# A change to a kernel

A Trainium2 kernel in Tile for eight cores. Each change is traced through the code before it is run; then its result is given, and at the end why.

## The inputs

From the reference program:

~~~python
kernel_name = 'mk_decoder_postln_d1_seqx_r8_6158b8'
~~~

The reference program's inputs, by name, type and shape, before any split over the cores:

~~~text
x: bfloat16 [32, 64, 128]
ctx_1024: bfloat16 [32, 64, 128]
L0_attn_in_proj_w: bfloat16 [384, 128]
L0_attn_in_proj_b: bfloat16 [384]
L0_attn_out_proj_w: bfloat16 [128, 128]
L0_attn_out_proj_b: bfloat16 [128]
L0_xattn_Wq: bfloat16 [128, 128]
L0_xattn_bq: bfloat16 [128]
L0_xattn_Wk: bfloat16 [128, 128]
L0_xattn_bk: bfloat16 [128]
L0_xattn_Wv: bfloat16 [128, 128]
L0_xattn_bv: bfloat16 [128]
L0_xattn_Wo: bfloat16 [128, 128]
L0_xattn_bo: bfloat16 [128]
L0_ffn_sW1: bfloat16 [1, 128, 512]
L0_ffn_sb1: bfloat16 [1, 512]
L0_ffn_sW2: bfloat16 [1, 512, 128]
L0_ffn_sb2: bfloat16 [1, 128]
L0_ffn_rW1: bfloat16 [15, 128, 256]
L0_ffn_rb1: bfloat16 [15, 256]
L0_ffn_rW2: bfloat16 [15, 256, 128]
L0_ffn_rb2: bfloat16 [15, 128]
L0_ffn_gW: bfloat16 [128, 15]
L0_ffn_gb: bfloat16 [15]
~~~

## The kernel

This version passes the check below.

~~~python
from concourse import mybir
import numpy as np
import ml_dtypes
AF = mybir.ActivationFunctionType
ALU = mybir.AluOpType
AX = mybir.AxisListType
BF = mybir.dt.bfloat16
F32 = mybir.dt.float32
EPS = 1e-5
def input_shard_spec():
    ax = ("core_a", "core_b", "hbm")
    return {"x": (None, ax, None), "ctx_1024": (ax, None, None)}
def _consts():
    p = np.arange(128)
    ident = np.eye(128)
    maskq = ((p[:, None] % 32) // 8 == np.arange(4)[None, :]).astype(np.float64)
    sel = np.zeros((128, 8, 32))
    for g in range(4):
        for b in range(8):
            sel[32 * g + b, b, :] = -1.0
    res = np.eye(128)
    res[0:127, 127] = -1.0
    res[127, :] = 0.0
    parts = [ident, maskq, -ident, sel.reshape(128, 256), res, 2.0 * res]
    return np.concatenate(parts, axis=1).astype(ml_dtypes.bfloat16)
def kernel(tc, ins, outs):
    with tc.manual_schedule():
        _body(tc, ins, outs)
def _body(tc, ins, outs):
    nc = tc.nc
    out = outs[0]
    V, A, G, SP = nc.vector, nc.scalar, nc.gpsimd, nc.sync
    def mm(o, l, r, start=True, stop=True, tp=None):
        return nc.tensor.matmul(o, lhsT=l, rhs=r, start=start, stop=stop, skip_group_check=True, tile_position=tp)
    T = nc.tensor.transpose
    cd = nc.inline_tensor(_consts(), name="kconsts")
    with tc.sbuf_pool(name="sb", bufs=1) as pool, tc.psum_pool(name="ps", bufs=1) as pp:
        def sb(name, shape, dt=BF):
            return pool.tile(shape, dt, name=name)
        def ps(name, shape, bank, dt=F32):
            return pp.tile(shape, dt, name=name, offset=2048 * bank)
        xs = [sb(f"xs{t}", [128, 128]) for t in range(2)]
        xv = ins["x"].rearrange("s (t b) e -> t b s e", t=2)
        ct = sb("ct", [128, 516])
        ws = sb("ws", [128, 2, 128])
        wv = sb("wv", [128, 128])
        inb = sb("inb", [1, 384])
        cs = sb("cs", [128, 2, 128])
        wos = sb("wos", [128, 128])
        wx = sb("wx", [128, 2, 128])
        NW = 512 + 3840
        W = sb("W", [128, NW + 144])
        Wb = sb("Wb", [128, NW + 144])
        bxt = sb("bxt", [16, 4, 32])
        bv = sb("bv", [1, 128])
        wop = sb("wop", [128, 2, 8, 128])
        vxb = sb("vxb", [128, 2, 16, 2, 32])
        res = sb("res", [128, 2, 128])
        ob = sb("ob", [1, 128])
        rb2 = sb("rb2", [15, 128])
        w2s = sb("w2s", [128, 4, 128])
        w2r = sb("w2r", [128, 15, 2, 128])
        G.dma_start(out=xs[1][:], in_=xv[1])
        G.dma_start(out=inb[:], in_=ins["L0_attn_in_proj_b"][:].unsqueeze(0))
        wsv = ins["L0_attn_in_proj_w"].rearrange("(k p) i -> p k i", p=128)
        G.dma_start(out=bv[:], in_=ins["L0_xattn_bv"][:].unsqueeze(0))
        SP.dma_start(out=ct[:, 0:132], in_=cd[:, 0:132])
        A.dma_start(out=ws[:, 0:2], in_=wsv[:, 0:2])
        SP.dma_start(out=xs[0][:], in_=xv[0])
        A.preload_act_table_set("natural_log_exp_and_others")
        SP.dma_start(out=wv[:], in_=wsv[:, 2])
        SP.dma_start(out=cs[:], in_=ins["ctx_1024"].rearrange("n t e -> (n t) e").rearrange("(t p) e -> p t e", p=128))
        SP.dma_start(out=wos[:], in_=ins["L0_attn_out_proj_w"][:, :])
        SP.dma_start(out=ct[:, 132:516], in_=cd[:, 132:516])
        for i, k in ((1, "v"), (0, "k")):
            SP.dma_start(out=wx[:, i, :], in_=ins["L0_xattn_W" + k][:, :])
        SP.dma_start(out=W[0:127, NW + 16:NW + 144], in_=ins["L0_xattn_Wq"][0:127, :])
        SP.dma_start(out=Wb[0:127, NW + 16:NW + 144], in_=ins["L0_xattn_Wq"][127:128, :].to_broadcast([127, 128]))
        SP.dma_start(out=W[0:127, 0:512], in_=ins["L0_ffn_sW1"][0, 0:127, :])
        SP.dma_start(out=Wb[0:127, 0:512], in_=ins["L0_ffn_sW1"][0, 127:128, :].to_broadcast([127, 512]))
        def load_w1(e0, e1):
            c = slice(512 + 256 * e0, 512 + 256 * e1)
            n = e1 - e0
            SP.dma_start(out=W[0:127, c].rearrange("d (e f) -> d e f", e=n),
                         in_=ins["L0_ffn_rW1"][e0:e1, 0:127, :].rearrange("e d f -> d e f"))
            SP.dma_start(out=Wb[0:127, c].rearrange("d (e f) -> d e f", e=n),
                         in_=ins["L0_ffn_rW1"][e0:e1, 127:128, :].rearrange("e d f -> d e f").to_broadcast([127, n, 256]))
        load_w1(0, 7)
        ones = sb("ones", [1, 256])
        V.memset(ones[:], 1.0)
        epst = sb("epst", [128, 1], F32)
        V.memset(epst[:], EPS)
        mhalf = sb("mhalf", [128, 1], F32)
        V.memset(mhalf[:], -0.5)
        nm = sb("nm", [128, 4, 32])
        V.memset(nm[:], 0.0)
        vX = sb("vX", [128, 2, 4, 4, 4, 9])
        G.memset(vX[:].rearrange("p a q h b c -> p (a q h b c)"), 0.0)
        x1n = sb("x1n", [128, 2, 128])
        V.memset(x1n[:, :, 127:128], 1.0)
        x2n = [sb(f"x2n{p}", [128, 128]) for p in range(2)]
        for p in range(2):
            V.memset(x2n[p][:, 127:128], 1.0)
        V.memset(bxt[:], 0.0)
        wqp = sb("wqp", [128, 16, 32])
        G.memset(wqp[:], 0.0)
        for b4 in range(4):
            G.memset(vX[32 * b4:32 * b4 + 32, :, :, :, b4, 8:9].rearrange("p a q h c -> p (a q h) c"), 1.0)
        G.memset(wop[:], 0.0)
        V.memset(vxb[:], 0.0)
        G.dma_start(out=ob[:], in_=ins["L0_attn_out_proj_b"][:].unsqueeze(0))
        G.dma_start(out=W[127:128, NW + 16:NW + 144], in_=ins["L0_xattn_bq"][:].unsqueeze(0))
        G.dma_start(out=Wb[127:128, NW + 16:NW + 144], in_=cd[127:128, 516:644])
        G.dma_start(out=bxt[:, :, 0:8], in_=ins["L0_xattn_bk"].rearrange("(c d) -> c d", d=8).unsqueeze(1).to_broadcast([16, 4, 8]))
        G.dma_start(out=res[0:127], in_=cd[0:127, 516:772].rearrange("p (a c) -> p a c", a=2))
        G.dma_start(out=res[127:128, 0, :], in_=ins["L0_xattn_bo"][:].unsqueeze(0))
        G.dma_start(out=res[127:128, 1, :], in_=ins["L0_ffn_sb2"][:, :])
        wo2 = ins["L0_xattn_Wo"].rearrange("(g c d) e -> g d c e", g=2, c=8)
        for g in range(2):
            for n2 in range(2):
                r = 64 * g + 32 * n2
                G.dma_start(out=wop[r:r + 8, n2, :, :], in_=wo2[g])
        G.dma_start(out=W[0:127, NW:NW + 15], in_=ins["L0_ffn_gW"][0:127, :])
        G.dma_start(out=Wb[0:127, NW:NW + 15], in_=ins["L0_ffn_gW"][127:128, :].to_broadcast([127, 15]))
        G.dma_start(out=W[127:128, NW:NW + 15], in_=ins["L0_ffn_gb"][:].unsqueeze(0))
        G.dma_start(out=W[127:128, 0:512], in_=ins["L0_ffn_sb1"][:, :])
        G.dma_start(out=W[127:128, 512:NW], in_=ins["L0_ffn_rb1"].rearrange("e f -> (e f)").unsqueeze(0))
        G.dma_start(out=rb2[:], in_=ins["L0_ffn_rb2"][:, :])
        def warm(n, bank):
            wt = ps(f"warm{len(warms)}", [128, 512], bank)
            warms.append(wt)
            for _ in range(n):
                mm(wt[:], ident, ct[:, 0:512])
        warms = []
        def fold(a, b):
            V.tensor_tensor(W[0:127, a:b], W[0:127, a:b], Wb[0:127, a:b], ALU.subtract)
        ident = ct[:, 0:128]
        maskq = ct[:, 128:132]
        negi = ct[:, 132:260]
        sel = ct[:, 260:516]
        xT = sb("xT", [128, 256])
        pwT = ps("pwT", [128, 2, 128], 5, BF)
        for k in range(2):
            T(pwT[:, k, :], ws[:, k, :], ident)
        for t in (1, 0):
            pxT = ps(f"pxT{t}", [128, 128], 4 if t == 0 else 2, BF)
            T(pxT[:], xs[t][:], ident)
            V.tensor_copy(xT[:, 128 * t:128 * t + 128], pxT[:])
        pQ = [ps(f"pQ{k}", [128, 256], 6 - 3 * k) for k in range(2)]
        for k in range(2):
            mm(pQ[k][:], inb[:, 0:128], ones[:], stop=False)
        maskf = sb("maskf", [128, 4], F32)
        V.tensor_copy(maskf[:], maskq)
        wT = sb("wT", [128, 3, 128])
        A.copy(wT[:, 0:2], pwT[:])
        pK = ps("pK", [128, 256], 7)
        pV = ps("pV", [128, 2, 128], 4)
        for t_, c in ((pQ[0], 0), (pQ[1], 0), (pK, 1)):
            mm(t_[:], wT[:, c, :], xT[:], start=(c == 1))
        pwV = ps("pwV", [128, 128], 5, BF)
        T(pwV[:], wv[:], ident)
        kT = sb("kT", [128, 8, 32])
        qbd = sb("qbd", [128, 8, 4, 32])
        pQv = [t_[:].rearrange("p (b s) -> p b s", b=8) for t_ in pQ]
        qv = V.tensor_tensor(qbd[:, :, 0:2].rearrange("p b h s -> p h b s"),
                             pQv[0].unsqueeze(1).to_broadcast([128, 2, 8, 32]),
                             maskq[:, 0:2].unsqueeze(2).unsqueeze(3).to_broadcast([128, 2, 8, 32]), ALU.mult)
        for h in (2, 3):
            qa = A.activation(qbd[:, :, h], pQv[1], AF.Copy, scale=maskf[:, h:h + 1])
            tc.declare_no_dep(qa.ins, qv.ins, reason="disjoint heads")
        V.tensor_copy(kT[:].rearrange("p b s -> p (b s)"), pK[:])
        V.tensor_copy(wT[:, 2], pwV[:])
        S1a = ps("S1a", [128, 4, 512], 0)
        for hq in range(4):
            r = slice(32 * hq, 32 * hq + 32)
            for b in range(8):
                mm(S1a[:, hq, 32 * b:32 * b + 32], qbd[r, b].rearrange("p h s -> p (h s)"), kT[r, b, :], tp=(32 * hq, 0))
        for bh in range(2):
            mm(pV[:, bh, :], ones[:, 0:128], inb[:, 256:384], start=(bh == 0), stop=False)
        for bh in range(2):
            mm(pV[:, bh, :], xT[:, 128 * bh:128 * bh + 128], wT[:, 2, :], start=False)
        for a in range(2):
            V.tensor_reduce(nm[:, 2 * a:2 * a + 2, 0:8],
                            S1a[:, 2 * a:2 * a + 2, 0:256].rearrange("p q (b k) -> p q b k", k=32), AX.X, ALU.max)
        pcT = ps("pcT", [128, 256], 7, BF)
        for t in range(2):
            T(pcT[:, 128 * t:128 * t + 128], cs[:, t, :], ident)
        cT = sb("cT", [128, 256])
        V.tensor_copy(cT[:], pcT[:])
        wop_perm = sb("wosp", [128, 4, 4, 8])
        V.tensor_copy(wop_perm[:], wos[:].rearrange("o (hq h d) -> o h hq d", hq=4, h=4))
        for b4 in range(4):
            r = slice(32 * b4, 32 * b4 + 32)
            A.copy(vX[r, :, :, :, b4, 0:8].rearrange("p a q h d -> p (a q h) d"), pV[r].rearrange("p a (g d) -> p (a g) d", d=8))
        pnT = ps("pnT", [128, 128], 5, BF)
        T(pnT[:], nm[:].rearrange("p q b -> p (q b)"), ident)
        nmT = sb("nmT", [128, 128])
        V.tensor_copy(nmT[:], pnT[:])
        S1b = S1a[:, :, 256:512]
        for hq in range(4):
            r = slice(32 * hq, 32 * hq + 32)
            for bh in range(2):
                for b4 in range(4):
                    b = 4 * bh + b4
                    mm(S1b[32 * b4:32 * b4 + 32, hq, 128 * bh:128 * bh + 128], kT[r, b, :],
                       qbd[r, b].rearrange("p h s -> p (h s)"), start=(bh == 0), stop=False, tp=(32 * hq, 32 * b4))
        pT = sb("pT", [128, 4, 256])
        for hq in range(4):
            r = slice(32 * hq, 32 * hq + 32)
            for bh in range(2):
                mm(S1b[:, hq, 128 * bh:128 * bh + 128], sel[r, 128 * bh:128 * bh + 128], nmT[r, :],
                   start=False, tp=(32 * hq, 0))
        poW = ps("poW", [128, 128], 5, BF)
        T(poW[:], wop_perm[:].rearrange("o h q d -> o (h q d)"), ident)
        owT = sb("owT", [128, 128])
        V.tensor_copy(owT[:], poW[:])
        pVr = ps("pVr", [128, 2, 128], 6)
        for p in range(2):
            mm(pVr[:, p, :], cT[:, 128 * p:128 * p + 128], wx[:, 1, :], start=(p == 0), stop=False)
            mm(pVr[:, p, :], ones[:, 0:128], bv[:], start=False)
        vr = sb("vr", [128, 2, 128])
        V.tensor_copy(vr[:], pVr[:])
        vd = nc.dram_tensor("vscratch", [256, 128], BF)
        SP.dma_start(out=vd[:, :].rearrange("(p t) e -> t p e", p=2), in_=vr[:])
        vd4 = vd[:, :].rearrange("(p n h r) (c d) -> p n r c h d", p=2, n=2, h=16, c=16)
        load_w1(7, 15)
        for p in range(2):
            for n2 in range(2):
                for r4 in range(4):
                    SP.dma_start(out=vxb[64 * n2 + r4:64 * n2 + 64:4, p, :, n2, 0:8], in_=vd4[p, n2, r4])
        SP.dma_start(out=w2s[:], in_=ins["L0_ffn_sW2"][0].rearrange("(p k) d -> p k d", k=4))
        SP.dma_start(out=w2r[:], in_=ins["L0_ffn_rW2"].rearrange("e (p j) d -> p e j d", j=2))
        for a in range(2):
            A.activation(pT[:, 2 * a:2 * a + 2, :], S1a[:, 2 * a:2 * a + 2, 256:512], AF.Exp, scale=8.0 ** -0.5)
        V.tensor_tensor(wqp[:, :, 0:8], W[:, NW + 16:NW + 144].rearrange("e (c d) -> e c d", d=8),
                        Wb[:, NW + 16:NW + 144].rearrange("e (c d) -> e c d", d=8), ALU.subtract)
        A1 = ps("A1", [128, 2, 4, 4, 9], 6)
        for hq in range(4):
            for bh in range(2):
                for h in range(4):
                    mm(A1[32 * h:32 * h + 32, bh, hq], pT[:, hq, 128 * bh + 32 * h:128 * bh + 32 * h + 32],
                       vX[:, bh, hq, h], tp=(0, 32 * h))
        pY = [ps(f"pY{t}", [128, 128], 4 + t) for t in range(2)]
        for t in range(2):
            mm(pY[t][:], xT[:, 128 * t:128 * t + 128], ident, stop=False)
            mm(pY[t][:], ones[:, 0:128], ob[:], start=False, stop=False)
        rc = sb("rc", [128, 2, 4, 4], F32)
        V.reciprocal(rc[:], A1[:, :, :, :, 8])
        om = sb("om", [128, 2, 4, 4, 8])
        oT = sb("oT", [128, 2, 128])
        for t in range(2):
            V.tensor_tensor(om[:, t].rearrange("p b q d -> p q b d"), A1[:, t, :, :, 0:8],
                            rc[:, t].unsqueeze(3).to_broadcast([128, 4, 4, 8]), ALU.mult)
        for t in range(2):
            V.transpose(oT[:, t, :], om[:, t].rearrange("p b q d -> p (b q d)"))
            mm(pY[t][:], oT[:, t, :], owT[:], start=False)
        def heads8(pt, wsrc, src, m=8):
            for c in range(16):
                for j in range(4):
                    mm(pt[32 * j:32 * j + m, c, :], wsrc[:, m * c:m * c + m], src(j),
                       start=(m == 32 and c % 8 == 0), tp=(0, 32 * j))
        cTv = cT[:].rearrange("e (n hh j r) -> e n hh j r", n=4, hh=4, j=4)
        csrc = lambda j: cTv[:, :, :, j, :].rearrange("e n hh r -> e (n hh) r")
        pKx = ps("pKx", [128, 16, 64], 2)
        for k in range(2):
            mm(pKx[:, 8 * k:8 * k + 8, :], bxt[:].rearrange("c j d -> c (j d)"),
               ct[0:16, 8 * k:8 * k + 8].unsqueeze(2).to_broadcast([16, 8, 64]), stop=False)
        heads8(pKx, wx[:, 0], csrc)
        st = sb("l1s", [128, 2, 6], F32)
        mv = sb("l1m", [128, 2, 2], F32)
        rs = sb("l1r", [128, 2], F32)
        for t in range(2):
            V.bn_stats(st[:, t, :], pY[t][:])
            V.bn_aggr(mv[:, t, :], st[:, t, :])
            A.activation(rs[:, t:t + 1], mv[:, t, 1:2], AF.Ln, bias=epst[:])
            A.activation(rs[:, t:t + 1], rs[:, t:t + 1], AF.Exp, scale=-0.5)
        x1s = sb("x1s", [128, 256])
        x1sv = x1s[:].rearrange("e (s b) -> e b s", b=8)
        px1 = [ps(f"px1{t}", [128, 128], 7 * t, BF) for t in range(2)]
        for t in range(2):
            V.tensor_scalar(x1n[:, t, 0:127], pY[t][:, 0:127], mv[:, t, 0:1], rs[:, t:t + 1], ALU.subtract, ALU.mult)
            T(px1[t][:], x1n[:, t, :], ident)
            cp = A.copy if t == 0 else V.tensor_copy
            cp(x1sv[:, 4 * t:4 * t + 4, :], px1[t][:].rearrange("e (b s) -> e b s", b=4))
        x1r = sb("x1r", [128, 8, 32])
        with tc.collective(replica_groups=[list(range(8))], shared_outs=[x1r[:]], sems=1) as cc:
            cc.remote_dma_broadcast_einops(x1r[:], x1s[:], remote_sem=cc.sems[0], rearrange="R p (S c) -> S p R c")
            cc.wait_inc(cc.sems[0], 16, acquire=[x1r[:]])
        warm(3, 6)
        def pm(t):
            return t.rearrange("p c (g r) -> p c g r", r=4)
        kx = sb("kx", [128, 16, 16, 4])
        qx = sb("qx", [128, 16, 16, 4])
        A.copy(kx[:].rearrange("p g c r -> p c g r"), pm(pKx[:]))
        fold(0, 2304)
        fold(2304, NW + 15)
        x1tok = sb("x1tok", [128, 4, 8, 8])
        G.tensor_copy(x1tok[:], x1r[:].rearrange("e R (n b) -> e n R b", n=4))
        x1v = x1r[:].rearrange("e (hh jl) (n jh r) -> e hh jl n jh r", jl=2, n=4, jh=2)
        pQx = ps("pQx", [128, 16, 64], 4)
        heads8(pQx, wqp[:].rearrange("e c d -> e (c d)"),
               lambda j: x1v[:, :, j // 2, :, j % 2, :].rearrange("e hh n r -> e n hh r"), m=32)
        warm(1, 6)
        qd = qx[:].rearrange("p g c r -> p c g r")
        A.copy(qd[:, :, 0:8], pm(pQx[:])[:, :, 0:8])
        A.copy(qd[:, :, 8:16], pm(pQx[:])[:, :, 8:16])
        kxv = kx[:].rearrange("p (n hh) c r -> p n hh (c r)", n=4)
        qxv = qx[:].rearrange("p (n hh) c r -> p n hh (c r)", n=4)
        S2 = [ps(f"S2{p}", [128, 4, 512], 4 * p) for p in range(2)]
        S2v = [S2[p][:, :, 0:256].rearrange("p j (h t) -> p j h t", h=4) for p in range(2)]
        E = [sb(f"E{p}", [128, 4, 4, 64]) for p in range(2)]
        En = [sb(f"En{p}", [128, 4, 4, 64]) for p in range(2)]
        mx = sb("mx", [128, 2, 64])
        rcx = sb("rcx", [128, 2, 64])
        for p in range(2):
            if p == 1:
                warm(1, 6)
            for n2 in range(2):
                n = 2 * p + n2
                for hh in range(4):
                    for j in range(4):
                        r = slice(32 * j, 32 * j + 8)
                        mm(S2v[p][64 * n2:64 * n2 + 64, j, hh, :], kxv[r, n, hh], qxv[r, n, hh],
                           start=(hh == 0), stop=False, tp=(32 * j, 64 * n2))
        for p in range(2):
            V.tensor_reduce(mx[:, p, :], S2v[p].rearrange("p j h t -> p t j h"), AX.XY, ALU.max)
            for j in range(4):
                mm(S2v[p][:, j], negi, mx[:, p, :].unsqueeze(1).to_broadcast([128, 4, 64]), start=False)
            A.activation(E[p][:].rearrange("p j h t -> p j (h t)"), S2[p][:, :, 0:256], AF.Exp, scale=128.0 ** -0.5)
        for p in range(2):
            pD = ps(f"pD{p}", [128, 64], 4 * p)
            for i in range(16):
                mm(pD[:], ident, E[p][:, i // 4, i % 4, :], start=(i == 0), stop=(i == 15))
            with nc.allow_low_precision(reason="softmax weights are bf16"):
                V.reciprocal(rcx[:, p, :], pD[:])
            V.tensor_tensor(En[p][:], E[p][:], rcx[:, p, :].unsqueeze(1).unsqueeze(1).to_broadcast([128, 4, 4, 64]), ALU.mult)
        obx = sb("obx", [128, 2, 8, 16, 4])
        A2 = [[ps(f"A2{p}{k}", [128, 8, 32], 4 * p + 1 + k) for k in range(2)] for p in range(2)]
        py = [ps(f"py{p}", [128, 128], 4 * p + 3) for p in range(2)]
        for p in range(2):
            for h in range(16):
                for g in range(2):
                    mm(A2[p][h // 8][64 * g:64 * g + 64, h % 8, :], vxb[:, p, h].rearrange("q n d -> q (n d)"),
                       En[p][:, h % 4, h // 4, 32 * g:32 * g + 32], tp=(0, 64 * g))
            mm(py[p][:], x1tok[:, 2 * p:2 * p + 2].rearrange("e n R b -> e (n R b)"), res[:, 0, :], stop=False)
            for k, eng in ((0, A.copy), (1, V.tensor_copy if p else A.copy)):
                eng(obx[:, p, :, 8 * k:8 * k + 8].rearrange("q c h r -> q h c r"),
                    A2[p][k][:].rearrange("q h (c r) -> q h c r", c=8))
        mvs = {}
        def ln_stats(name, y, act=False):
            s_ = sb(name + "s", [128, 6], F32)
            m_ = sb(name + "m", [128, 2], F32)
            r_ = sb(name + "r", [128, 1], F32)
            V.bn_stats(s_[:], y)
            V.bn_aggr(m_[:], s_[:])
            if act:
                A.activation(r_[:], m_[:, 1:2], AF.Ln, bias=epst[:])
                A.activation(r_[:], r_[:], AF.Exp, scale=-0.5)
                mvs[name] = (m_, r_)
                return
            G.tensor_scalar(r_[:], m_[:, 1:2], EPS, None, ALU.add)
            G.tensor_tensor(r_[:], r_[:], mhalf[:], ALU.pow)
            mvs[name] = (m_, r_)
        def ln_apply(name, dst, y):
            m_, r_ = mvs[name]
            V.tensor_scalar(dst, y, m_[:, 0:1], r_[:], ALU.subtract, ALU.mult)
        for p in range(2):
            for c in range(8):
                for n2 in range(2):
                    mm(py[p][64 * n2:64 * n2 + 64, :], obx[:, p, c].rearrange("q h r -> q (h r)"), wop[:, n2, c, :],
                       start=False, tp=(0, 64 * n2))
            ln_stats(f"l2{p}", py[p][:], act=True)
        A.preload_act_table_set("gelu_and_others")
        warm(2, 4)
        x2T = [sb(f"x2T{p}", [128, 128]) for p in range(2)]
        def x2_finish(p):
            px2 = ps(f"px2{p}", [128, 128], 4 * p, BF)
            T(px2[:], x2n[p][:], ident)
            V.tensor_copy(x2T[p][:], px2[:])
        gate = sb("gate", [128, 2, 15], F32)
        gT = [sb(f"gT{p}", [15, 128]) for p in range(2)]
        pl = ps("pl", [128, 2, 16], 7)
        plv = pl[:, :, 0:15]
        def logits(p):
            mm(pl[:, p, 0:15], x2T[p][:], W[:, NW:NW + 15], start=(p == 0))
        rt = {n: sb("rt" + n, [128, 2, k], F32) for n, k in
              (("m8", 8), ("d", 15), ("th", 15), ("msk", 15), ("den", 15), ("ex", 15), ("sm", 1))}
        gbf = sb("gbf", [128, 2, 15])
        def router(p):
            m8, d, th, msk, den, ex, sm = (rt[n][:, p, :] for n in ("m8", "d", "th", "msk", "den", "ex", "sm"))
            lg = pl[:, p, 0:15]
            V.max(m8, lg)
            V.tensor_tensor(d, lg, m8[:, 0:1].to_broadcast([128, 15]), ALU.subtract)
            A.activation(th, d, AF.Tanh, scale=0.5)
            V.tensor_tensor(msk, lg, m8[:, 2:3].to_broadcast([128, 15]), ALU.is_ge)
            yield
            V.tensor_scalar(den, th, -1.0, 1.0, ALU.mult, ALU.add)
            V.reciprocal(den, den)
            yield
            V.scalar_tensor_tensor(ex, th, 1.0, den, ALU.add, ALU.mult)
            V.tensor_reduce(sm, ex, AX.X, ALU.add)
            V.tensor_tensor(ex, ex, msk, ALU.mult)
            yield
            V.reciprocal(sm, sm)
            V.tensor_tensor(gate[:, p, :], ex, sm.to_broadcast([128, 15]), ALU.mult)
            V.tensor_copy(gbf[:, p, :], gate[:, p, :])
            yield
        def gate_T(p):
            pg = ps(f"pg{p}", [128, 128], 4, BF)
            T(pg[0:15, :], gbf[:, p, :], ident)
            V.tensor_copy(gT[p][:], pg[0:15, :])
        w1sv = W[:, 0:512].rearrange("d (p k) -> d k p", k=4)
        w1rv = W[:, 512:NW].rearrange("d (e p j) -> d e j p", e=15, j=2)
        groups = [[("s", k) for k in range(4)] + [("r", e, j) for e in (0, 1) for j in (0, 1)]]
        for e0, e1 in ((2, 6), (6, 10), (10, 13), (13, 15)):
            groups.append([("r", e, j) for e in range(e0, e1) for j in (0, 1)])
        NG = len(groups)
        steps = [(p, g) for p in range(2) for g in range(NG)]
        hbs, ygs = {}, {}
        F = [None, None]
        def up(i):
            p, g = steps[i]
            grp = groups[g]
            H = ps(f"H{i}", [128, 8, 128], 2 * (i % 2))
            for k, ch in enumerate(grp):
                w = w1sv[:, ch[1], :] if ch[0] == "s" else w1rv[:, ch[1], ch[2], :]
                mm(H[:, k, :], w, x2T[p][:], start=(k % 4 == 0))
            hb = sb(f"hb{i}", [128, 8, 128])
            A.activation(hb[:, 0:len(grp), :], H[:, 0:len(grp), :], AF.Gelu)
            if i == len(steps) - 1:
                A.preload_act_table_set("natural_log_exp_and_others")
            hbs[i] = hb
        def down(i):
            p, g = steps[i]
            grp, hb = groups[g], hbs[i]
            exps = [(ch[1], k) for k, ch in enumerate(grp) if ch[0] == "r" and ch[2] == 0]
            ne = len(exps)
            Y = ps(f"Y{i}", [128, 4, 128], 6 + i % 2)
            for q, (e, k) in enumerate(exps):
                mm(Y[:, q, :], hb[:, k, :], w2r[:, e, 0, :], start=(q == 0), stop=False)
                mm(Y[:, q, :], hb[:, k + 1, :], w2r[:, e, 1, :], start=False)
            if g == 0:
                F[p] = ps(f"F{p}", [128, 128], 5 - p)
                mm(F[p][:], x2T[p][:], res[:, 1, :], start=True, stop=False)
                for k in range(4):
                    mm(F[p][:], hb[:, k, :], w2s[:, k, :], start=False, stop=False)
            yg = sb(f"yg{i}", [128, 4, 128])
            e0 = exps[0][0]
            V.tensor_tensor(yg[:, 0:ne, :], Y[:, 0:ne, :],
                            gate[:, p, e0:e0 + ne].unsqueeze(2).to_broadcast([128, ne, 128]), ALU.mult)
            if ne >= 2 and i < NS - 4 and g < NG - 1:
                h = ne // 2
                G.tensor_tensor(yg[:, 0:h, :], yg[:, 0:h, :], yg[:, ne - h:ne, :], ALU.add)
                ne = ne - h
            ygs[i] = (yg, ne)
        def acc(i):
            p, g = steps[i]
            yg, ne = ygs[i]
            for q in range(ne):
                mm(F[p][:], ident, yg[:, q, :], start=False)
            if g == 1:
                mm(F[p][:], gT[p][:], rb2[:], start=False)
        every = [sb(f"every{p}", [64, 8, 256]) for p in range(2)]
        ov = out.rearrange("(R p n) (u two) e -> p (n u) R (two e)", R=8, p=2, two=2)
        yo = [sb(f"yo{p}", [128, 128]) for p in range(2)]
        def finish(p):
            ln_apply(f"l3{p}", yo[p][:], F[p][:])
            with tc.collective(replica_groups=[list(range(8))], shared_outs=[every[p][:]], sems=1) as cc:
                cc.remote_dma_broadcast_einops(every[p][:], yo[p][:], remote_sem=cc.sems[0],
                                               repeat="R (p two) f -> S p R (two f)", sizes={"two": 2})
                cc.wait_inc(cc.sems[0], 16, acquire=[every[p][:]])
                SP.dma_start(out=ov[p], in_=every[p][:])
        NS = len(steps)
        for p in range(2):
            ln_apply(f"l2{p}", x2n[p][:, 0:127], py[p][:, 0:127])
            if p == 0:
                x2_finish(0)
        logits(0)
        rg = [router(p) for p in range(2)]
        next(rg[0])
        up(0)
        x2_finish(1)
        for _ in rg[0]:
            pass
        logits(1)
        up(1)
        up(2)
        LAG = 4
        for i in range(2, NS + LAG):
            if 2 < i < NS:
                up(i)
            if i - 2 < NS:
                down(i - 2)
                next(rg[1], None)
            if i == 3:
                gate_T(0)
            if i == 6:
                gate_T(1)
            if 0 <= i - LAG:
                acc(i - LAG)
                if steps[i - LAG][1] == NG - 1:
                    ln_stats(f"l3{steps[i - LAG][0]}", F[steps[i - LAG][0]][:], act=(i - LAG == NS - 1))
                if i - LAG == NG:
                    finish(0)
        finish(1)
~~~

## The check

Each version is built for the chip and then run in the instruction-level simulator with its race detector on. The run must end, and the outputs must be finite and agree with the reference within bounds. A version can fail by a data race, a semaphore race, a deadlock, NaN or inf, wrong values, a read of memory that it has not written, or a refusal by the build. The simulator fills memory that was never written with NaN and refuses most reads of bytes that still belong to an earlier tile. Tile gives a tile its slot at its first write; tiles of one tag take their slots in the order in which the code first writes them, while other ready work may be reordered; a deadlock over slots is found when the kernel is built.

## Change 1, to the kernel above

~~~diff
--- before.py
+++ after.py
@@ -51,7 +51,7 @@
         NW = 512 + 3840
         W = sb("W", [128, NW + 144])
         Wb = sb("Wb", [128, NW + 144])
-        bxt = sb("bxt", [16, 4, 32])
+        bxt = sb("bxt", [128, 4, 32])
         bv = sb("bv", [1, 128])
         wop = sb("wop", [128, 2, 8, 128])
         vxb = sb("vxb", [128, 2, 16, 2, 32])
@@ -64,6 +64,9 @@
         G.dma_start(out=inb[:], in_=ins["L0_attn_in_proj_b"][:].unsqueeze(0))
         wsv = ins["L0_attn_in_proj_w"].rearrange("(k p) i -> p k i", p=128)
         G.dma_start(out=bv[:], in_=ins["L0_xattn_bv"][:].unsqueeze(0))
+        G.dma_start(out=ob[:], in_=ins["L0_attn_out_proj_b"][:].unsqueeze(0))
+        G.dma_start(out=W[127:128, NW + 16:NW + 144], in_=ins["L0_xattn_bq"][:].unsqueeze(0))
+        G.dma_start(out=Wb[127:128, NW + 16:NW + 144], in_=cd[127:128, 516:644])
         SP.dma_start(out=ct[:, 0:132], in_=cd[:, 0:132])
         A.dma_start(out=ws[:, 0:2], in_=wsv[:, 0:2])
         SP.dma_start(out=xs[0][:], in_=xv[0])
@@ -86,6 +89,8 @@
             SP.dma_start(out=Wb[0:127, c].rearrange("d (e f) -> d e f", e=n),
                          in_=ins["L0_ffn_rW1"][e0:e1, 127:128, :].rearrange("e d f -> d e f").to_broadcast([127, n, 256]))
         load_w1(0, 7)
+        SP.dma_start(out=W[0:127, NW:NW + 15], in_=ins["L0_ffn_gW"][0:127, :])
+        SP.dma_start(out=Wb[0:127, NW:NW + 15], in_=ins["L0_ffn_gW"][127:128, :].to_broadcast([127, 15]))
         ones = sb("ones", [1, 256])
         V.memset(ones[:], 1.0)
         epst = sb("epst", [128, 1], F32)
@@ -95,7 +100,7 @@
         nm = sb("nm", [128, 4, 32])
         V.memset(nm[:], 0.0)
         vX = sb("vX", [128, 2, 4, 4, 4, 9])
-        G.memset(vX[:].rearrange("p a q h b c -> p (a q h b c)"), 0.0)
+        V.memset(vX[:].rearrange("p a q h b c -> p (a q h b c)"), 0.0)
         x1n = sb("x1n", [128, 2, 128])
         V.memset(x1n[:, :, 127:128], 1.0)
         x2n = [sb(f"x2n{p}", [128, 128]) for p in range(2)]
@@ -105,27 +110,23 @@
         wqp = sb("wqp", [128, 16, 32])
         G.memset(wqp[:], 0.0)
         for b4 in range(4):
-            G.memset(vX[32 * b4:32 * b4 + 32, :, :, :, b4, 8:9].rearrange("p a q h c -> p (a q h) c"), 1.0)
+            V.memset(vX[32 * b4:32 * b4 + 32, :, :, :, b4, 8:9].rearrange("p a q h c -> p (a q h) c"), 1.0)
         G.memset(wop[:], 0.0)
         V.memset(vxb[:], 0.0)
-        G.dma_start(out=ob[:], in_=ins["L0_attn_out_proj_b"][:].unsqueeze(0))
-        G.dma_start(out=W[127:128, NW + 16:NW + 144], in_=ins["L0_xattn_bq"][:].unsqueeze(0))
-        G.dma_start(out=Wb[127:128, NW + 16:NW + 144], in_=cd[127:128, 516:644])
-        G.dma_start(out=bxt[:, :, 0:8], in_=ins["L0_xattn_bk"].rearrange("(c d) -> c d", d=8).unsqueeze(1).to_broadcast([16, 4, 8]))
-        G.dma_start(out=res[0:127], in_=cd[0:127, 516:772].rearrange("p (a c) -> p a c", a=2))
-        G.dma_start(out=res[127:128, 0, :], in_=ins["L0_xattn_bo"][:].unsqueeze(0))
-        G.dma_start(out=res[127:128, 1, :], in_=ins["L0_ffn_sb2"][:, :])
-        wo2 = ins["L0_xattn_Wo"].rearrange("(g c d) e -> g d c e", g=2, c=8)
-        for g in range(2):
-            for n2 in range(2):
-                r = 64 * g + 32 * n2
-                G.dma_start(out=wop[r:r + 8, n2, :, :], in_=wo2[g])
-        G.dma_start(out=W[0:127, NW:NW + 15], in_=ins["L0_ffn_gW"][0:127, :])
-        G.dma_start(out=Wb[0:127, NW:NW + 15], in_=ins["L0_ffn_gW"][127:128, :].to_broadcast([127, 15]))
-        G.dma_start(out=W[127:128, NW:NW + 15], in_=ins["L0_ffn_gb"][:].unsqueeze(0))
-        G.dma_start(out=W[127:128, 0:512], in_=ins["L0_ffn_sb1"][:, :])
-        G.dma_start(out=W[127:128, 512:NW], in_=ins["L0_ffn_rb1"].rearrange("e f -> (e f)").unsqueeze(0))
-        G.dma_start(out=rb2[:], in_=ins["L0_ffn_rb2"][:, :])
+        G.dma_start(out=bxt[0:16, :, 0:8], in_=ins["L0_xattn_bk"].rearrange("(c d) -> c d", d=8).unsqueeze(1).to_broadcast([16, 4, 8]))
+        def late_loads():
+            G.dma_start(out=res[0:127], in_=cd[0:127, 516:772].rearrange("p (a c) -> p a c", a=2))
+            G.dma_start(out=res[127:128, 0, :], in_=ins["L0_xattn_bo"][:].unsqueeze(0))
+            G.dma_start(out=res[127:128, 1, :], in_=ins["L0_ffn_sb2"][:, :])
+            wo2 = ins["L0_xattn_Wo"].rearrange("(g c d) e -> g d c e", g=2, c=8)
+            for g in range(2):
+                for n2 in range(2):
+                    r = 64 * g + 32 * n2
+                    G.dma_start(out=wop[r:r + 8, n2, :, :], in_=wo2[g])
+            G.dma_start(out=W[127:128, NW:NW + 15], in_=ins["L0_ffn_gb"][:].unsqueeze(0))
+            G.dma_start(out=W[127:128, 0:512], in_=ins["L0_ffn_sb1"][:, :])
+            G.dma_start(out=W[127:128, 512:NW], in_=ins["L0_ffn_rb1"].rearrange("e f -> (e f)").unsqueeze(0))
+            G.dma_start(out=rb2[:], in_=ins["L0_ffn_rb2"][:, :])
         def warm(n, bank):
             wt = ps(f"warm{len(warms)}", [128, 512], bank)
             warms.append(wt)
@@ -264,7 +265,7 @@
         pKx = ps("pKx", [128, 16, 64], 2)
         for k in range(2):
             mm(pKx[:, 8 * k:8 * k + 8, :], bxt[:].rearrange("c j d -> c (j d)"),
-               ct[0:16, 8 * k:8 * k + 8].unsqueeze(2).to_broadcast([16, 8, 64]), stop=False)
+               ident[:, 8 * k:8 * k + 8].unsqueeze(2).to_broadcast([128, 8, 64]), stop=False)
         heads8(pKx, wx[:, 0], csrc)
         st = sb("l1s", [128, 2, 6], F32)
         mv = sb("l1m", [128, 2, 2], F32)
@@ -285,6 +286,7 @@
         x1r = sb("x1r", [128, 8, 32])
         with tc.collective(replica_groups=[list(range(8))], shared_outs=[x1r[:]], sems=1) as cc:
             cc.remote_dma_broadcast_einops(x1r[:], x1s[:], remote_sem=cc.sems[0], rearrange="R p (S c) -> S p R c")
+            late_loads()
             cc.wait_inc(cc.sems[0], 16, acquire=[x1r[:]])
         warm(3, 6)
         def pm(t):
@@ -485,21 +487,21 @@
         logits(1)
         up(1)
         up(2)
-        LAG = 4
-        for i in range(2, NS + LAG):
+        sched = {4: [0], 5: [1], 6: [2], 7: [3, 4], 8: [5], 9: [6], 10: [7], 11: [8, 9]}
+        for i in range(2, NS + 2):
             if 2 < i < NS:
                 up(i)
+            if i == 7:
+                gate_T(1)
             if i - 2 < NS:
                 down(i - 2)
                 next(rg[1], None)
             if i == 3:
                 gate_T(0)
-            if i == 6:
-                gate_T(1)
-            if 0 <= i - LAG:
-                acc(i - LAG)
-                if steps[i - LAG][1] == NG - 1:
-                    ln_stats(f"l3{steps[i - LAG][0]}", F[steps[i - LAG][0]][:], act=(i - LAG == NS - 1))
-                if i - LAG == NG:
-                    finish(0)
+            for k in sched.get(i, ()):
+                acc(k)
+                if steps[k][1] == NG - 1:
+                    ln_stats(f"l3{steps[k][0]}", F[steps[k][0]][:], act=(k == NS - 1))
+            if i == 9:
+                finish(0)
         finish(1)
~~~

### Trace

1. Hunks in order.
 - `bxt` grows from 16 to 128 partitions, 256 bytes per partition as before.
 - The `ob`, `W[127:128, NW + 16:...]` and `Wb[127:128, ...]` loads move to the front of the G queue.
 - The gate weight loads into `W` and `Wb`, `[0:127, NW:NW + 15]`, move from G to SP.
 - The `vX` memsets (zeros, then the ones column) move from G to V.
 - The `bxt` load targets `bxt[0:16, :, 0:8]`. `res`, `wop`, row 127 of `W` and `rb2` go into `late_loads()`.
 - The `pKx` bias matmul contracts over 128 rows, with `ident` in place of `ct[0:16]`.
 - `late_loads()` is called between the x1 broadcast and its `wait_inc`.
 - The last loop gets a table `sched`, ends at `NS + 2`, and runs `gate_T(1)` at i = 7 before `down`.

2. `bxt`: do rows 16..127 hold data? `V.memset(bxt[:], 0.0)` covers the whole tile, so all 128 rows are zero. The load then fills 16 rows, columns 0:8 of each 32-block. The G load overlaps the memset, so Tile orders the two. The source is `[16, 4, 8]`, which matches `bxt[0:16, :, 0:8]`.

3. Bias matmul: stationary `[128, 128]`, moving `ident[:, 8k:8k+8]` broadcast to `[128, 8, 64]`, which is 512 columns into half of `pKx`, 2048 bytes and so one bank (2 for k = 0, 3 for k = 1). Does the longer contraction change the sum? For column c < 16 the identity is 1 only at row c, and rows 16..127 are zero on both sides. The result stays `bxt[c]`. `ident` is bound before this line and `ct[:, 0:132]` is loaded early. Both operands start at partition 0. The values agree.

4. Early loads: `ob`, `W` and `Wb` are created before the first `G.dma_start`, and `cd` exists. `wqp` reads all 128 rows of columns NW+16..NW+143: rows 0:127 come from SP, row 127 from G, both earlier in the code. On row 127, bq minus the constant row `-ident[127]`/`res` slice is the same subtraction as before, since `cd[127:128, 516:644]` is unchanged.

5. Gate weights on SP: plain copies with no cast, which the Trainium skill assigns to HWDGE. The broadcast source repeats, which is allowed on a source; the destinations are distinct. The first reader is `fold(2304, NW + 15)`, rows 0:127, later in code. The reads wait on the new queue's completion through Tile.

6. `vX` on V: memset of zeros over the tile, then four `[32, ...]` memsets at partitions 0, 32, 64, 96 of column 8 at `b4`. `A.copy` later writes columns 0:8 in the same partitions. The ones column is not overwritten, and the A1 matmuls read `vX[:, bh, hq, h]` after both. Cross-engine edges are Tile's; V may write SBUF. Closed.

7. `late_loads()`: does any reader come before the call? `res` is read first in `py` (`res[:, 0, :]`), after the collective. `wop` is read in the `py` loop, `rb2` in `acc` at g == 1, and `W[127, 0:NW+15]` in `logits` and `up`. Both `fold` calls touch rows 0:127 only. `wqp` uses columns above NW+15. None precedes the call, so no unwritten byte is read. `wop` was zeroed by G earlier, and its four loads at r = 0, 32, 64, 96 overlap that memset and are ordered after it.

8. Does placing ordinary loads before `cc.wait_inc(cc.sems[0], 16, acquire=[x1r[:]])` disturb the semaphore? The loads name no `cc.sems[0]`; they complete on Tile's own DMA semaphores. They neither read `x1s` nor write `x1r`. None of them waits for a peer, so a G queue holding them before the wait still drains on every core. `finish` also puts a DMA inside its collective, after the wait rather than before it. How the builder treats a write to a tile outside `shared_outs` here is not printed; the loads' dependencies are otherwise plain tile accesses. This position remains the less certain one.

9. `sched`, with NS = 10 and NG = 5; steps 0..4 are p = 0 and 5..9 are p = 1. Loop i = 2..11 runs `down(0)` to `down(9)`.
 - i = 4: `acc(0)`; `ygs[0]` was set at i = 2 and `F[0]` exists.
 - i = 5: `acc(1)`, g == 1, reads `gT[0]` from `gate_T(0)` at i = 3.
 - i = 7: `acc(3)`, `acc(4)`; `down(4)` ran at i = 6. `ln_stats("l30")` follows, with all five groups of `F[0]` summed.
 - i = 8: `acc(5)`; `down(5)` at i = 7 started `F[1]`.
 - i = 9: `acc(6)`, step (1, 1), reads `gT[1]`, made at i = 7. Then `finish(0)`, with "l30" in `mvs`.
 - i = 11: `down(9)` first, then `acc(8)` and `acc(9)`, `ln_stats("l31")` with `act` true; `finish(1)` follows.
 Every step 0..9 appears once. No sum is lost or doubled.

10. Bank 4: `pg1` and `F1` both have offset 2048·4. Could `gate_T(1)` at i = 7 overwrite `F1`? `down(5)`, which creates `F[1]`, runs at i = 7 after `gate_T(1)`. So `pg1` is written and copied to `gT[1]` before `F1` opens with `start=True`. As the Trainium skill says of PSUM, `first_mm` clears the bank's bits, so the transpose's leftovers do not add. The V copy precedes the F1 write in tracked order. The order of these two lines is what closes this.

11. `gbf[:, 1]` for `gate_T(1)`: `rg[1]` is advanced at i = 2, 3, 4, 5; its fourth segment writes `gbf` at i = 5, before i = 7. `pl` shares bank 7 with `Y1`; the last `lg` read is in the first segment at i = 2, and `Y1` is written at i = 3.

12. Other banks: `H` uses 0-1 and 2-3, `Y` 6 and 7, `F0` bank 5, `F1` bank 4. Two `acc` calls at i = 7 write only `F0`, those at i = 11 only `F1`. `yg` and `hb` tiles carry separate names, so delayed reads are safe. PE order always has a producer earlier in the code, so no cycle arises.

13. Weighing: data, banks and order all close. The riskiest new access is the load group inside the collective, whose targets have no reader before the block ends and no tie to `cc.sems[0]`. The reuse of bank 4 is closed by `gate_T(1)` standing before `down(i - 2)`. The forecast is that the version passes.

Verdict before the run: it passes the check (chance of passing: 86 in 100).

### Result

The version passed the check.

## Why change 1 passed

A near version deadlocked:

~~~text
concourse.bass_interp.DeadlockException: Deadlock detected!
Tile pg1_1061 (needed by I-1062, InstMatmult from kernel.py::412) is waiting for a slot of tag 'offset=8192 bytes=2048 bufs=1 align_bytes=32' of pool 'ps' (bufs=1); all of that tag's slots are held by F1_1021.
If the tiles on a line above must be live at the same time, raise bufs= for their tag or give some of them another tag.
If tiles on the same bytes must be live at the same time, give one of them other bytes, for example with offset= or a larger ring window.
Core 0, ins I-1063, InstTensorCopy from kernel.py::413 deadlocked waiting for instruction I-1062, InstMatmult from kernel.py::412 to complete in instruction I-1063
[cut]
~~~

From that version to this one:

~~~diff
--- before.py
+++ after.py
@@ -492,4 +492,6 @@
             if 2 < i < NS:
                 up(i)
+            if i == 7:
+                gate_T(1)
             if i - 2 < NS:
                 down(i - 2)
@@ -497,6 +499,4 @@
             if i == 3:
                 gate_T(0)
-            if i == 8:
-                gate_T(1)
             for k in sched.get(i, ()):
                 acc(k)
~~~

The tightest place is PSUM bank 4. `pg1` comes from `ps(f"pg{p}", [128, 128], 4, BF)` and `F1` from `ps(f"F{p}", [128, 128], 5 - p)`, so both need the single slot at offset 8192. By the task's rule a tile takes its slot at its first write, and the message shows that slot with `bufs=1`.

In this version `if i == 7: gate_T(1)` stands before `down(i - 2)`. At i = 7 the transpose writes `pg1`, `V.tensor_copy(gT[p][:], pg[0:15, :])` empties it, and then `down(5)`, step (1, 0), opens `F1`. Its input is ready: the fourth advance of `rg[1]` writes `gbf` at i = 5.

The near version called `gate_T(1)` at i = 8, after `down(5)` had opened `F1`. The message says so: `pg1_1061`, needed by I-1062, waits for a slot held by `F1_1021`, and I-1063, the copy into `gT`, waits for I-1062. `F1` stays live until `acc(9)`, the statistics and `finish(1)`, while `acc(6)` needs `gT[1]`, the product of that copy. The cycle cannot end. The message names the slot and its holder; the later part of the chain follows from the code.

The other moves hold because each first reader comes after its load: `res`, `wop` and `rb2` are read only after the collective, and `bxt` is zeroed on all 128 rows.

On a chip. No chip run of this version is shown, and a pass in the simulator leaves that open.

The trace in hindsight. Step 10 decided it: it found the shared bank and the ordering line. It asked only about an overwrite; the near run shows the penalty is a slot deadlock.

Step 12's inference is false in "PE order always has a producer earlier in the code, so no cycle arises": the near version also makes `gT[1]` (i = 8) before `acc(6)` (i = 9), yet it deadlocked.

Step 4 is false in "the constant row `-ident[127]`/`res` slice": columns 516:644 hold `res` alone, row 127 is zero, and `-ident` sits at 132:260.

Step 8 is false in "a G queue holding them before the wait": this `cc.wait_inc` executes nothing and holds no engine. Its builder doubt, a guess, is settled by the pass.

To carry over. When a short-lived PSUM tile is moved in a pipelined loop, check that its first write comes before the first write of any long-lived tile at the same offset whose release depends on its result.
